# A change to a kernel

A Trainium2 kernel in Tile for eight cores. Each change is traced through the code before it is run; then its result is given, and at the end why.

## The reference

~~~python
import numpy as np
import jax
import jax.numpy as jnp
def _softmax(x, axis=-1):
    return jax.nn.softmax(x, axis=axis)
def _gelu(x):
    return jax.nn.gelu(x, approximate=True)
def _silu(x):
    return jax.nn.silu(x)
def _sigmoid(x):
    return jax.nn.sigmoid(x)
def _layernorm(x, axis=-1, eps=1e-05):
    m = jnp.mean(x, axis=axis, keepdims=True)
    v = jnp.var(x, axis=axis, keepdims=True)
    return (x - m) / jnp.sqrt(v + eps)
def _scatter_add(tgt, idx, src, axis=0):
    return tgt.at[idx].add(src)
def _segment_sum(src, seg, n):
    return jax.ops.segment_sum(src, seg, n)
kernel_name = 'mk_prb_d1_jaxref_r8_0d6f52'
def setup_float32(seed: int=0):
    np.random.seed(seed)
    _w = jnp.asarray
    def _L0_attn_setup():
        import jax, jax.numpy as jnp
        import numpy as np
        DIM_IN, DIM_K, DIM_V, N_QUERY = (128, 128, 128, 8)
        def _kaiming_uniform(key, shape):
            fan_in = shape[-2] if len(shape) > 1 else shape[-1]
            gain = 1.0 / np.sqrt(3.0)
            bound = gain * np.sqrt(3.0 / fan_in)
            return jax.random.uniform(key, shape, jnp.float32, -bound, bound)
        key = jax.random.key(0)
        kx, kq, kk, kv, ko = jax.random.split(key, 5)
        x = jax.random.normal(kx, (4, 256, DIM_IN), dtype=jnp.float32)
        proj_q = _kaiming_uniform(kq, (N_QUERY, DIM_IN, DIM_K))
        proj_k = _kaiming_uniform(kk, (DIM_IN, DIM_K))
        proj_v = _kaiming_uniform(kv, (DIM_IN, DIM_V))
        proj_o = _kaiming_uniform(ko, (N_QUERY, DIM_IN, DIM_V))
        return {'x': x, 'proj_q': proj_q, 'proj_k': proj_k, 'proj_v': proj_v, 'proj_o': proj_o}
    _L0_attn_in = _L0_attn_setup()
    def _L0_ffn_setup():
        import jax, jax.numpy as jnp
        import numpy as np
        A, M, H = (4, 128, 128)
        E, N = (8, 512)
        key = jax.random.key(0)
        kx, k1, k2 = jax.random.split(key, 3)
        x = jax.random.normal(kx, (A, M, H), dtype=jnp.float32)
        w1 = jax.random.normal(k1, (E, H, N), dtype=jnp.float32) * 0.02
        w2 = jax.random.normal(k2, (E, N, H), dtype=jnp.float32) * 0.02
        return {'x': x, 'w1': w1, 'w2': w2}
    _L0_ffn_in = _L0_ffn_setup()
    _d = {'L0_attn_x': _L0_attn_in['x'], 'L0_attn_proj_q': _L0_attn_in['proj_q'], 'L0_attn_proj_k': _L0_attn_in['proj_k'], 'L0_attn_proj_v': _L0_attn_in['proj_v'], 'L0_attn_proj_o': _L0_attn_in['proj_o'], 'L0_ffn_w1': _L0_ffn_in['w1'], 'L0_ffn_w2': _L0_ffn_in['w2']}
    _x0 = _d['L0_attn_x']
    _d['L0_attn_x'] = jax.random.normal(jax.random.fold_in(jax.random.key(0), 1), (8, 1024, 128), dtype=_x0.dtype)
    del _x0
    return _d
def reference_float32(L0_attn_x, L0_attn_proj_q, L0_attn_proj_k, L0_attn_proj_v, L0_attn_proj_o, L0_ffn_w1, L0_ffn_w2):
    def _L0_attn_ref(x, proj_q, proj_k, proj_v, proj_o):
        import jax, jax.numpy as jnp
        import numpy as np
        DIM_IN, DIM_K, DIM_V, N_QUERY = (128, 128, 128, 8)
        def _kaiming_uniform(key, shape):
            fan_in = shape[-2] if len(shape) > 1 else shape[-1]
            gain = 1.0 / np.sqrt(3.0)
            bound = gain * np.sqrt(3.0 / fan_in)
            return jax.random.uniform(key, shape, jnp.float32, -bound, bound)
        Q = jnp.einsum('bnd,hdk->bhnk', x, proj_q)
        K = jnp.einsum('bmd,dk->bmk', x, proj_k)
        V = jnp.einsum('bmd,dv->bmv', x, proj_v)
        logits = jnp.einsum('bhnk,bmk->bhnm', Q, K)
        weights = jax.nn.softmax(logits, axis=-1)
        O = jnp.einsum('bhnm,bmv->bhnv', weights, V)
        Y = jnp.einsum('bhnv,hdv->bnd', O, proj_o)
        return Y
    def _L0_ffn_ref(x, w1, w2):
        import jax, jax.numpy as jnp
        import numpy as np
        A, M, H = (4, 128, 128)
        E, N = (8, 512)
        mid = jnp.einsum('amh,ehn->aemn', x, w1)
        out = jnp.einsum('aemn,enh->amh', mid, w2)
        return out
    x = L0_attn_x
    xn = _layernorm(x, axis=-1)
    x = x + _L0_attn_ref(xn, L0_attn_proj_q, L0_attn_proj_k, L0_attn_proj_v, L0_attn_proj_o) + _L0_ffn_ref(xn, L0_ffn_w1, L0_ffn_w2)
    return x
_drawn_inputs = setup_float32
def setup_float32(seed=0):
    import zlib
    import numpy as np
    out = dict(_drawn_inputs(seed))
    spreads = {}
    factors = {}
    for name, (base, spread) in spreads.items():
        noise = np.random.default_rng([zlib.crc32(name.encode()), seed]).standard_normal(out[name].shape)
        drawn = base * np.exp(spread * noise) if base else spread * noise
        out[name] = jnp.asarray(drawn.astype(out[name].dtype))
    for name, factor in factors.items():
        out[name] = (out[name] * factor).astype(out[name].dtype)
    return out
def setup_inputs():
    return {k: jnp.asarray(v).astype(jnp.bfloat16) for k, v in setup_float32(0).items()}
def reference(**inputs):
    out = reference_float32(**{k: v.astype(jnp.float32) for k, v in inputs.items()})
    return jax.tree.map(lambda v: v.astype(jnp.bfloat16), out)
~~~

## The kernel

This version passes the check below.

~~~python
from contextlib import ExitStack
import concourse.bass as bass
from concourse import mybir
from concourse.libnrt import PhysicalAddress, get_dma_mask_from_physical, logical_to_physical_core_id
from concourse.masks import make_identity
BF = mybir.dt.bfloat16
F32 = mybir.dt.float32
ACT = mybir.ActivationFunctionType
ALU = mybir.AluOpType
ET = mybir.EngineType
CORES = ("core_a", "core_b", "hbm")
NH = 8
NB = 8
CB = 2
NC = NB // CB
CQ = CB * 128
GROUP = [list(range(8))]
def input_shard_spec():
    return {
        "L0_attn_x": (CORES, None, None),
        "L0_ffn_w1": (CORES, None, None),
        "L0_ffn_w2": (CORES, None, None),
    }
def kernel(tc, ins, outs):
    nc = tc.nc
    x = ins["L0_attn_x"][0].rearrange("(p j) d -> p j d", j=NB)
    wq, wk = ins["L0_attn_proj_q"], ins["L0_attn_proj_k"]
    wv, wo = ins["L0_attn_proj_v"], ins["L0_attn_proj_o"]
    w1, w2 = ins["L0_ffn_w1"][0], ins["L0_ffn_w2"][0]
    out = outs[0][:, :, :].rearrange("r (p j) d -> p r (j d)", j=NB)
    with ExitStack() as ctx:
        const = ctx.enter_context(tc.sbuf_pool(name="const", bufs=1))
        ptp = ctx.enter_context(tc.sbuf_pool(name="ptp", bufs=4))
        small = ctx.enter_context(tc.sbuf_pool(name="small", bufs=4))
        ring = ctx.enter_context(tc.psum_pool(name="ring", bufs=3))
        accp = ctx.enter_context(tc.psum_pool(name="accp", bufs=2))
        def ctile(shape, dt, name):
            return const.tile(shape, dt, name=name)
        xt = ctile([128, NB, 128], BF, "xt")
        wk_t = ctile([128, 128], BF, "wk_t")
        wv_t = ctile([128, 128], BF, "wv_t")
        wo_t = ctile([128, 4, 2, 128], BF, "wo_t")
        wq_t = ctile([128, NH, 128], BF, "wq_t")
        w1_t = ctile([128, 512], BF, "w1_t")
        w2_t = ctile([128, 4, 128], BF, "w2_t")
        wor = wo[:, :, :].rearrange("(a two) d v -> a (two d) v", two=2).rearrange("a (p e) v -> p a e v", e=2)
        wqr = wq[:, :, :].rearrange("h d k -> d h k")
        nc.sync.dma_start(out=xt[:, 0:4], in_=x[:, 0:4])
        nc.scalar.dma_start(out=xt[:, 4:8], in_=x[:, 4:8])
        nc.sync.dma_start(out=wo_t[:], in_=wor)
        nc.scalar.dma_start(out=wv_t[:], in_=wv[:, :])
        nc.scalar.preload_act_table_set("natural_log_exp_and_others")
        nc.sync.dma_start(out=wk_t[:], in_=wk[:, :])
        nc.sync.dma_start(out=wq_t[:, 0:2], in_=wqr[:, 0:2])
        nc.sync.dma_start(out=wq_t[:, 2:8], in_=wqr[:, 2:8])
        nc.sync.dma_start(out=w1_t[:], in_=w1[:, :])
        nc.sync.dma_start(out=w2_t[:], in_=w2[:, :].rearrange("(c n) h -> n c h", n=128))
        warm = ctile([128, 512], BF, "warm")
        nc.vector.memset(warm[:], 0.0)
        eps_t = ctile([128, 1], F32, "eps_t")
        nc.vector.memset(eps_t[:], 1e-5)
        ident = ctile([128, 128], BF, "ident")
        make_identity(nc, ident[:])
        qv = ctile([128, NB, NH, 258], BF, "qv")
        nc.gpsimd.memset(qv[:, :, :, 256:257], 1.0)
        mean_w = ctile([128, 1], BF, "mean_w")
        nc.vector.memset(mean_w[:], 1.0 / 512)
        xn = ctile([128, NB, 128], BF, "xn")
        xnT = ctile([128, NB, 128], BF, "xnT")
        xnTf = xnT[:].rearrange("p j t -> p (j t)")
        kT = ctile([128, NB, 128], BF, "kT")
        xbar = ctile([128, 1], BF, "xbar")
        nkbar = ctile([128, 1], F32, "nkbar")
        yacc = ctile([128, NB, 128], F32, "yacc")
        yout = ctile([128, NB, 128], BF, "yout")
        every = ctile([128, NC, 8, CQ], BF, "every")
        woT = ctile([128, 1152], BF, "woT")
        bw = ctile([128, NH, 128], BF, "bw")
        ge = ctile([128, 128], BF, "ge")
        gall = ctile([128, 8, 128], BF, "gall")
        g_t = ctile([128, 128], BF, "g_t")
        def slot(dt=F32):
            return ring.tile([128, 1024], dt, name="slot", tag="slot")
        def flat(ap):
            return ap.rearrange("p a b -> p (a b)")
        cc = ctx.enter_context(tc.collective(replica_groups=GROUP, shared_outs=[gall[:], every[:]], sems=1 + NC))
        ctx.enter_context(tc.manual_schedule(engines={ET.PE, ET.Activation, ET.DVE, ET.SP}))
        st = ctile([128, NB, 6], F32, "st")
        mv = ctile([128, NB, 2], F32, "mv")
        lnv = ctile([128, NB], F32, "lnv")
        rstd = ctile([128, NB], F32, "rstd")
        def stats(js):
            for j in js:
                nc.vector.bn_stats(st[:, j], xt[:, j])
        def aggr(js):
            for j in js:
                nc.vector.bn_aggr(mv[:, j], st[:, j])
            sl = slice(js[0], js[-1] + 1)
            nc.scalar.activation(lnv[:, sl], mv[:, sl, 1], ACT.Ln, bias=eps_t[:])
            nc.scalar.activation(rstd[:, sl], lnv[:, sl], ACT.Exp, scale=-0.5)
        def apply(js):
            for j in js:
                nc.vector.tensor_scalar(xn[:, j], xt[:, j], mv[:, j, 0:1], rstd[:, j:j + 1],
                                        ALU.subtract, ALU.mult)
        def transposes(u):
            xps[u] = slot(BF)
            for i in range(4):
                nc.tensor.transpose(xps[u][:, i * 128:(i + 1) * 128], xn[:, 4 * u + i], ident[:])
        def evac_transposes(u):
            nc.vector.tensor_copy(xnTf[:, u * 512:(u + 1) * 512], xps[u][:, 0:512])
        xps = {}
        def wo_transposes(u):
            ps = slot(BF)
            if u == 0:
                nc.tensor.transpose(ps[:, 0:128], wv_t[:], ident[:])
            for i in range(4):
                nc.tensor.transpose(ps[:, 128 + i * 128:256 + i * 128], wo_t[:, 2 * u + i // 2, i % 2], ident[:])
            if u == 0:
                nc.scalar.copy(woT[:, 0:640], ps[:, 0:640])
            else:
                nc.scalar.copy(woT[:, 640:1152], ps[:, 128:640])
        def bw_half(u):
            ps = slot()
            rhs = woT[:, 128 + u * 512:640 + u * 512].rearrange("v (a e p) -> v a p e", a=2, e=2)
            nc.tensor.matmul(ps[:, 0:512], woT[:, 0:128], rhs, start=True, stop=True)
            nc.scalar.copy(flat(bw[:, 4 * u:4 * u + 4]), ps[:, 0:512])
        ps = slot()
        for i in range(7):
            nc.tensor.matmul(ps[:, 0:512], warm[:, 0:128], warm[:], start=True, stop=True)
        stats(range(0, 4))
        aggr(range(0, 4))
        stats(range(4, 8))
        wo_transposes(0)
        apply(range(0, 4))
        bw_half(0)
        transposes(0)
        aggr(range(4, 8))
        evac_transposes(0)
        kps = accp.tile([128, 512], F32, name="acc", tag="acc")
        for j in range(4):
            nc.tensor.matmul(kps[:, 0:1], xn[:, j], mean_w[:], start=(j == 0), stop=(j == 3))
        nc.vector.tensor_copy(xbar[:], kps[:, 0:1])
        nc.tensor.matmul(kps[:, 1:2], wk_t[:], xbar[:], start=True, stop=True)
        nc.vector.tensor_scalar(nkbar[:], kps[:, 1:2], -1.0, None, ALU.mult)
        items = []
        def k_item(u):
            def fill(ps):
                if u == 1:
                    transposes(1)
                    evac_transposes(1)
                nc.tensor.matmul(ps[:, 0:512], wk_t[:], xnTf[:, u * 512:(u + 1) * 512], start=True, stop=True)
            def evac(ps):
                nc.scalar.activation(flat(kT[:, 4 * u:4 * u + 4]), ps[:, 0:512], ACT.Identity, bias=nkbar[:])
                if u == 0:
                    apply(range(4, 8))
            items.append((fill, evac, None))
        def p_item(h, u, eng):
            def fill(ps):
                nc.tensor.matmul(ps[:, 0:512], wq_t[:, h], xnTf[:, u * 512:(u + 1) * 512], start=True, stop=True)
                for i in range(4):
                    nc.tensor.matmul(ps[:, 512 + i * 128:640 + i * 128], xnT[:, 4 * u + i], bw[:, h],
                                     start=True, stop=True)
            def evac(ps):
                dst = qv[:, 4 * u:4 * u + 4, h, 0:256].rearrange("p j (t d) -> p t j d", t=2)
                src = ps[:].rearrange("p (t j d) -> p t j d", t=2, j=4)
                if eng == "a":
                    nc.scalar.copy(dst, src)
                else:
                    nc.vector.tensor_copy(dst, src)
            items.append((fill, evac, None))
        accs = {}
        def s_item(h, c, s):
            state = {}
            def fill(ps):
                for i in range(4):
                    nc.tensor.matmul(ps[:, i * CQ:(i + 1) * CQ], kT[:, s * 4 + i], qv[:, c * CB:(c + 1) * CB, h, 0:128],
                                     start=True, stop=True)
            def evac(ps):
                state["pt"] = pt = ptp.tile([128, 4, CQ], BF, name="pt", tag="pt")
                nc.scalar.activation(flat(pt[:]), ps[:], ACT.Exp)
            def post():
                pt = state["pt"]
                if s == 0:
                    accs[h, c] = accp.tile([128, 512], F32, name="acc", tag="acc")
                acc = accs[h, c]
                for i in range(4):
                    kb = s * 4 + i
                    for qb in range(CB):
                        nc.tensor.matmul(acc[:, qb * 129:(qb + 1) * 129], pt[:, i, qb * 128:(qb + 1) * 128],
                                         qv[:, kb, h, 128:257], start=(kb == 0 and qb == 0),
                                         stop=(kb == NB - 1 and qb == CB - 1), skip_group_check=True)
                if s == 1:
                    finish(h, c)
            items.append((fill, evac, post))
        def ffn_item():
            def fill(ps):
                for j in range(NB):
                    nc.tensor.matmul(ps[:, j * 128:(j + 1) * 128], xnT[:, j], g_t[:], start=True, stop=True)
            def evac(ps):
                nc.vector.tensor_tensor(flat(yacc[:, 0:CB]), ps[:, 0:CQ], flat(yacc[:, 0:CB]), ALU.add)
                nc.vector.tensor_tensor(flat(yacc[:, CB:NB]), ps[:, CQ:1024], flat(xt[:, CB:NB]), ALU.add)
            items.append((fill, evac, None))
        def finish(h, c):
            acc = accs.pop((h, c))
            rl = small.tile([128, CB], F32, name="rl", tag="rl")
            a = acc[:, 0:CB * 129].rearrange("p (j d) -> p j d", j=CB)
            nc.vector.reciprocal(rl[:], a[:, :, 128])
            for i in range(CB):
                b = c * CB + i
                prev = xt[:, b] if c == 0 and h == 0 else yacc[:, b]
                nc.vector.scalar_tensor_tensor(yout[:, b] if h == NH - 1 else yacc[:, b],
                                               a[:, i, 0:128], rl[:, i:i + 1], prev, ALU.mult, ALU.add)
            if h == NH - 1:
                gather(c)
        def ffn_weights():
            w1T = ctile([128, 4, 128], BF, "w1T")
            ps = slot(BF)
            for c in range(4):
                nc.tensor.transpose(ps[:, c * 128:(c + 1) * 128], w1_t[:, c * 128:(c + 1) * 128], ident[:])
            nc.vector.tensor_copy(flat(w1T[:]), ps[:, 0:512])
            def second():
                ps = slot()
                for c in range(4):
                    nc.tensor.matmul(ps[:, 0:128], w1T[:, c], w2_t[:, c], start=(c == 0), stop=(c == 3))
                nc.vector.tensor_copy(ge[:], ps[:, 0:128])
                inc = cc.remote_dma_broadcast_einops(gall[:], ge[:], remote_sem=cc.sems[0], repeat="R p f -> S p R f")
                cc.wait_inc(cc.sems[0], inc, acquire=[gall[:]])
                gs = ctile([128, 4, 128], F32, "gs")
                nc.gpsimd.tensor_tensor(gs[:], gall[:, 0:4], gall[:, 4:8], ALU.add)
                nc.gpsimd.tensor_tensor(gs[:, 0:2], gs[:, 0:2], gs[:, 2:4], ALU.add)
                nc.gpsimd.tensor_tensor(g_t[:], gs[:, 0], gs[:, 1], ALU.add)
            return second
        def gather(c):
            mine = flat(yout[:, c * CB:(c + 1) * CB])
            cols = slice(c * CQ, (c + 1) * CQ)
            nc.sync.dma_start(out=out[:, 0, cols], in_=mine)
            for arm in tc.SwitchCoreId([ET.Pool, ET.SP], n=256):
                rank = arm.logical % 8
                phys = [logical_to_physical_core_id(arm.logical - rank + r, arm.node_id_4) for r in range(8)]
                root = [p for p in range(128) if physical(p, arm.node_id_4) == arm.logical - rank][0]
                masks = {}
                for r in range(1, 8):
                    p = [p for p in range(128) if physical(p, arm.node_id_4) == arm.logical - rank + r][0]
                    masks[r] = get_dma_mask_from_physical(p, root)
                if rank == 0:
                    total = sum(bin(m).count("1") for m in masks.values())
                    cc.wait_inc(cc.sems[1 + c], total, acquire=[every[:, c]])
                    nc.sync.dma_start(out=out[:, 1:8, cols], in_=every[:, c, 1:8])
                else:
                    pa = PhysicalAddress.from_phys(root, node_id=arm.node_id_4)
                    cc.remote_dma(every[:, c, rank], mine, remote_sem=cc.sems[1 + c],
                                  pid=pa.pnc, routing_id=pa.rid, dma_engine_mask=masks[rank])
        def physical(p, node):
            from concourse.libnrt import physical_to_logical_core_id
            return physical_to_logical_core_id(p, node)
        k_item(0)
        p_item(0, 0, "a")
        p_item(1, 0, "v")
        p_item(2, 0, "a")
        k_item(1)
        s_item(0, 0, 0)
        p_item(0, 1, "v")
        s_item(0, 0, 1)
        p_item(1, 1, "v")
        for h in range(1, NH):
            s_item(h, 0, 0)
            if h + 2 < NH:
                p_item(h + 2, 0, "v")
            s_item(h, 0, 1)
            if h + 1 < NH:
                p_item(h + 1, 1, "a" if h % 2 else "v")
            if h == NH - 2:
                ffn_item()
        for c in range(1, NC):
            for h in range(NH):
                s_item(h, c, 0)
                s_item(h, c, 1)
        D = 2
        n = len(items)
        for i in range(n + D):
            if i < n:
                fill, evac, _ = items[i]
                ps = slot()
                fill(ps)
                evac(ps)
            if i >= D and items[i - D][2]:
                items[i - D][2]()
            if i == 2:
                wo_transposes(1)
            if i == 3:
                bw_half(1)
            if i == 10:
                second = ffn_weights()
            if i == 12:
                second()
~~~

## The check

Each version is built for the chip and then run in the instruction-level simulator with its race detector on. The run must end, and the outputs must be finite and agree with the reference within bounds. A version can fail by a data race, a semaphore race, a deadlock, NaN or inf, wrong values, a read of memory that it has not written, or a refusal by the build. The simulator fills memory that was never written with NaN and refuses most reads of bytes that still belong to an earlier tile. Tile gives a tile its slot at its first write; tiles of one tag take their slots in the order in which the code first writes them, while other ready work may be reordered; a deadlock over slots is found when the kernel is built. The race detector takes semaphore waits and drains, with what follows from them, as order. Queue order serves between TensorE's matmuls and transposes, except in the row-tile case below; on another engine it does not order a compute instruction's write after an earlier compute instruction's read, whatever the distance. It also counts as data races, when nothing orders them, two engines on one PSUM bank and 32-partition quadrant, reads included; two matmuls from different row tiles of one tiling mode into one bank and quadrant; and two Pool instructions in which different Q7 cores both read or both write the same 16 partitions, the cores being counted from each operand's start partition. A wait on an engine's compute instruction covers its earlier compute instructions. Most reads of SBUF or PSUM bytes last written under another tensor's name are refused, padding included.

## Change 1, to the kernel above

~~~diff
--- before.py
+++ after.py
@@ -177,7 +177,7 @@
                                      start=True, stop=True)
             def evac(ps):
                 state["pt"] = pt = ptp.tile([128, 4, CQ], BF, name="pt", tag="pt")
-                nc.scalar.activation(flat(pt[:]), ps[:], ACT.Exp)
+                nc.scalar.activation(flat(pt[:]), ps[:], ACT.Exp, scale=100.0)
             def post():
                 pt = state["pt"]
                 if s == 0:
~~~

### Trace

1. The diff has one hunk, in `s_item`'s `evac`. `nc.scalar.activation(flat(pt[:]), ps[:], ACT.Exp)` gains `scale=100.0`. It reads the `slot` tile in PSUM (two banks, `[128, 1024]` fp32) and writes the `pt` tile (`[128, 4, 256]` bf16, tag `pt`, bufs 4). No semaphore, tag, shape or index changes.

2. Is the operand legal? An immediate scale is an ordinary ACTIVATE operand. `aggr` already issues `nc.scalar.activation(rstd[:, sl], lnv[:, sl], ACT.Exp, scale=-0.5)`, so the same function with an immediate scale is built elsewhere in this kernel. The function stays Exp, so the table set loaded by `preload_act_table_set("natural_log_exp_and_others")` still serves. The build has nothing new to refuse here.

3. Does order or slot use move? The instruction keeps its engine, its input and its output. Its readers are the matmuls in `post`, two items later, through `state["pt"]`. First trip: item 5 is `s_item(0, 0, 0)`, evacuated at i = 5 and posted at i = 7. A middle one, `s_item(0, 0, 1)`, is item 7, posted at i = 9. The last, `s_item(7, 3, 1)`, is posted at i = n + 1. The waits derive from the same accesses, and the ring of 3 and `ptp` of 4 are written in the same sequence. No race or slot cycle can arise from a constant.

4. What does the instruction now compute? The Trainium skill's ScalarE page gives `out = func(scale * in + bias)`, so `pt` becomes exp(100·S) where it was exp(S). The question is the size of S.

5. S comes from `matmul(ps[...], kT[:, s * 4 + i], qv[:, c * CB:(c + 1) * CB, h, 0:128])`, with the contraction over 128 key dims. The weights are uniform with bound (1/√3)·√(3/128) = 1/√128 ≈ 0.088, variance 1/384. Rows of `xn` are layer-normalized, with squared norm near 128. Each Q or K element therefore has variance about 128/384 = 1/3.

6. A logit sums 128 products with variance 1/9 each: variance about 14.2, standard deviation about 3.8. No 1/√d factor appears in the reference or in `p_item`.

7. Does some subtraction hold S down? `k_item` adds `bias=nkbar[:]`, the negated mean key of the first 512 tokens. That shifts every logit of a query row by one constant and leaves the spread among keys near 3.8. No row maximum is subtracted before Exp. In the passing kernel the exponent stays around ±20 at its extremes, well below the fp32 limit near 88.7.

8. With the new scale the exponents have a standard deviation near 380. exp overflows once S > 0.887, which is z > 0.24, or roughly 40 percent of entries. In the first trip, `s_item(0, 0, 0)` fills 128 × 1024 logits, so tens of thousands exceed the limit. Could a saturated Exp give the largest finite fp32 instead? The skill gives +Inf→+Inf for a +Inf input but not the saturation value of a finite overflow. `pt` is bf16, and FLT_MAX rounded to nearest in bf16 is inf as well, so the usual rounding reaches inf either way.

9. Following it onward: `post` multiplies `pt` by `qv[:, kb, h, 128:257]`. Columns 128 to 255 are value products of both signs and column 256 is 1.0. With inf in many keys of a row, the value columns sum +inf and -inf, giving NaN, and the row sum in column 128 of `a` is inf. `reciprocal` gives 0, and `scalar_tensor_tensor` then forms NaN·0 or inf·0, both NaN, into `yacc`.

10. Could normalization cancel the factor? Even without overflow, the softmax would be taken of 100·S, which differs from the reference. Here overflow comes first, so the non-finite value appears before any comparison.

11. Remaining places: `ffn_item`, `gather` and the broadcast read other data or carry `yout` onward, and their semaphore totals do not depend on values. They complete and deliver the NaN into `out`.

12. Weighing: order, slots and legality are untouched. The overflow is certain on every schedule, at the first score evacuation, well before the final comparison. The forecast is inf in `pt` and then NaN in the outputs.

Verdict before the run: it produces NaN or inf (chance of passing: 2 in 100).

### Result

The version produced NaN or inf.

~~~text
concourse.bass_interp.WorkerFailure: Worker process crashed during simulation: 1 (exit code 1), 2 (exit code 1), 3 (exit code 1), 4 (exit code 1), 5 (exit code 1), 6 (exit code 1), 7 (exit code 1), 8 (exit code 1)
Worker 1 raised bass_rust.NonfiniteError: dt.float32@slot_263_set:[[1024, 128], [1, 1024]]_acted has 53610 nonfinite elements, 40.90118408203125%
(The other workers' errors are in this exception's `raised`, and on stderr.)
~~~

## Why change 1 failed

Another version passed the same check. Against the failing version:

~~~diff
--- before.py
+++ after.py
@@ -177,7 +177,7 @@
                                      start=True, stop=True)
             def evac(ps):
                 state["pt"] = pt = ptp.tile([128, 4, CQ], BF, name="pt", tag="pt")
-                nc.scalar.activation(flat(pt[:]), ps[:], ACT.Exp, scale=100.0)
+                nc.scalar.activation(flat(pt[:]), ps[:], ACT.Exp, bias=-50.0)
             def post():
                 pt = state["pt"]
                 if s == 0:
~~~

The fault is `scale=100.0` on the Exp in `s_item`. By the Trainium skill's ScalarE page the result is `func(scale * in + bias)`, so `pt` would hold exp(100·S), where S is what the kT–qv matmuls leave in `ps`. fp32 exp overflows above about 88.7, hence for S above 0.887. With weights of variance 1/384 and normalized rows, S has a standard deviation near 3.8, so about 40 percent of entries pass that limit. The message counts 53610 of 128 × 1024 = 131072 elements, 40.9 percent. The tensor it names is the fp32 `_acted` value of a slot, so the overflow is in the activation itself; that this was the first score tile is likely, as the message does not name the item.

The repair is that same line: `scale=100.0` goes and `bias=-50.0` comes. It is a cure. A constant exp(-50) multiplies the numerators and the ones column alike, and `reciprocal(rl[:], a[:, :, 128])` divides it out, while the exponents stay well inside fp32 for these logits. It is still a fixed shift, not a row maximum.

A chip would be harmed too (not run there): by the code the weights would be formed from exp(100·S) where the reference takes softmax of S, so they would be wrong whatever value an overflowing Exp gives.

The trace in hindsight. The forecast was right. Steps 6 and 8 decided it: deviation near 3.8 and "roughly 40 percent" against 40.9 reported.

Step 7 is false in "the mean key of the first 512 tokens": with `"(p j) d -> p j d"` and j = 0 to 3, the 512 tokens are those whose index modulo 8 is below 4.

Step 11 is false in "read other data": `ffn_item` adds `flat(yacc[:, 0:CB])`, which `finish` writes. Its "complete and deliver the NaN" was not run, since every worker stopped with exit code 1.

The doubt in step 8 over finite saturation is settled for the simulator: the fp32 activation result is already nonfinite before bf16. The ±20 extreme in step 7 is an estimate.

To carry over. When a change scales the input of an Exp that has no row maximum subtracted, estimate the spread of the scaled logits against 88.7. A constant bias cancels in the softmax division, whereas a scale does not.
